# A change to a kernel

A Trainium2 kernel in raw Bass. Each change is traced through the code before it is run; then its result is given, and at the end why.

## The inputs

From the reference program:

~~~python
kernel_name = 'mk_cond_resid_d4_seqx_r8_717b29'
~~~

The reference program's inputs, by name, type and shape:

~~~text
x: float32 [32, 32, 512]
itok_B_0_15: int32 [32]
itok_B_0_2: int32 [32]
itok_B_3_7: int32 [32]
itok_Bx16_0_63: int32 [32, 16]
itok_B_207_1644: int32 [32]
L0_cond_weights: float32 [16, 32, 32]
L1_cond_W: float32 [512, 512]
L1_cond_lora_A: float32 [5, 512, 32]
L1_cond_lora_B_w: float32 [512, 32]
L2_cond_weight: float32 [8, 512, 512]
L3_cond_Wq: float32 [4096, 512]
L3_cond_Wk: float32 [1024, 512]
L3_cond_Wv: float32 [1024, 512]
L3_cond_Wo: float32 [512, 4096]
L3_cond_q_norm_w: float32 [128]
L3_cond_k_norm_w: float32 [128]
L3_cond_k_cache: float32 [64, 32, 8, 128]
L3_cond_v_cache: float32 [64, 32, 8, 128]
~~~

## The kernel

This version passes the check below. Parts that the changes do not touch are left out, as marked.

~~~python
from contextlib import ExitStack
import concourse.bass as bass
import numpy as np
from concourse import mybir
F32 = mybir.dt.float32
F32R = mybir.dt.float32r
I32 = mybir.dt.int32
ALU = mybir.AluOpType
ACT = mybir.ActivationFunctionType
AX_X = mybir.AxisListType.X
P = 128
BANK = 512
B, S, H = 32, 32, 512
TOK = B * S
TT = TOK // P
# ... lines 16 to 21 left out
D, HQ, HK = 128, 32, 8
REP = HQ // HK
QW = REP * D
WE = QW + 2 * D
QK = QW + D
PAGES, PS, NPP = 64, 32, 16
# ... lines 28 to 31 left out
QS = REP * S
PG = NPP + 1
# ... lines 34 to 36 left out
SCALE = float(1.0 / np.sqrt(D))
HALF = D // 2
# ... lines 39 to 44 left out
def f32(ap):
    return ap.bitcast(F32)
class Bench:
    def __init__(self, nc, ctx, prefix):
        self.nc, self.ctx, self.prefix = nc, ctx, prefix
    def sb(self, name, shape, dt=F32):
        return self.ctx.enter_context(self.nc.sbuf_tensor(f"{self.prefix}_{name}", shape, dt))
    def psum(self, name, shape):
        return self.ctx.enter_context(self.nc.psum_tensor(f"{self.prefix}_{name}", shape, F32))
    def sem(self, name):
        return self.ctx.enter_context(self.nc.semaphore(f"{self.prefix}_{name}"))
# ... lines 56 to 58 left out
    def sb(self, name, shape, dt=F32):
        size = -(-4 * int(np.prod(shape[1:])) // 32) * 32
        assert self.at + size <= self.end, (name, self.at + size - self.end)
        tile = self.nc.alloc_sbuf_tensor_at(f"{self.prefix}_{name}", shape, dt, offset=self.at)
        self.at += size
        return tile
def three_pass(pe, out, w_hi, w_lo, x_hi, x_lo, first, last):
    pe.matmul(out, w_lo, x_hi, start=first, stop=False)
    pe.matmul(out, w_hi, x_lo, start=False, stop=False)
    return pe.matmul(out, w_hi, x_hi, start=False, stop=last)
def stage_layers(nc, inp, ident, xT_hi, xT_lo, tabs, len_i, x, spare_a, spare_b, wn0, w_in, x3_d):
    with ExitStack() as ctx:
# ... lines 71 to 109 left out
        nw, nw_neg = (w1n[:, 3, i * 2 * D:(i + 1) * 2 * D].rearrange("p (a d) -> p a d", a=2) for i in range(2))
        ps = [m.psum(f"ps{i}", [P, BANK]) for i in range(8)]
# ... lines 112 to 167 left out
        BY_ACT, BY_DVE = (((1,), (1, 3), (1,), (1, 3)), ((1,), (1, 2), (1,), (1,))), (((0, 2, 3), (0, 2), (0, 2, 3), (0, 2)), ((0, 2), (0,), (0, 2), (0, 2)))
# ... lines 169 to 196 left out
        with nc.Block() as block:
# ... lines 198 to 233 left out
            def _(pool):
# ... lines 235 to 247 left out
                g.tensor_tensor(a_lo[:], a_n[:], f32(a_hi[:]), ALU.subtract).then_inc(a_split, 1)
# ... lines 249 to 252 left out
                g.tensor_scalar(bw_t[0:R, :], bw_n[:], 0.5, None, ALU.mult).then_inc(bw_ready, 1)
                pool.wait_ge(trig_done, 2)
                sin, cos = trig
                lo, hi = slice(0, HALF), slice(HALF, D)
                def table(i, half, values, weights):
                    w = weights.rearrange("p (a d) -> p a d", a=1).broadcast_to([P, TT, HALF])
                    g.tensor_tensor(tabs[:, i, :, half], values, w, ALU.mult)
# ... lines 260 to 265 left out
            def _(pe):
# ... lines 267 to 269 left out
                for n, u in enumerate(uses):
                    kind, i = u
                    bank = ps[n % 8]
# ... lines 273 to 285 left out
                    elif kind == "low":
# ... lines 287 to 290 left out
                        for k in range(KC):
                            t = three_pass(pe, bank[:, 0:LR], xT_hi[:, k, tok], xT_lo[:, k, tok], a_hi[:, k, :], a_lo[:, k, :],
# ... lines 293 to 297 left out
                    elif kind == "L1":
# ... lines 299 to 303 left out
                        for k in range(KC):
                            three_pass(pe, bank[:], xT_hi[:, k, tok], xT_lo[:, k, tok], w1_hi[:, k, :], w1_lo[:, k, :],
                                       k == 0, False)
                        end(u, pe.matmul(bank[:], low_t[:, i, :], bw_t[:], start=False, stop=True))
                    elif kind == "L2":
# ... lines 309 to 311 left out
                        for k in range(KC):
                            g = i * KC + k
                            pe.wait_ge(picked_act, picks_done(BY_ACT, g))
                            pe.wait_ge(picked_dve, picks_done(BY_DVE, g))
# ... lines 316 to 322 left out
            def _(act):
# ... lines 324 to 328 left out
                for t, last, block_of_w0, weights in blocks_of(W0_TILES["act"], state):
                    placed = act.activation(block_of_w0, weights, ACT.Copy)
                    if last:
# ... lines 332 to 338 left out
                for i, u in enumerate(uses):
                    bank, kind, j = ps[i % 8], *u
# ... lines 341 to 370 left out
            def _(dve):
# ... lines 372 to 383 left out
                def angles():
# ... lines 385 to 391 left out
                    link(v.tensor_scalar(pos[:], pos[:], base[:, 0:1], None, ALU.add))
                    for t in range(TT):
                        v.tensor_scalar(angle[:, t, :], inv[:], pos[:, t:t + 1], None, ALU.mult)
                    v.tensor_scalar(nw[:, 0, :], nw[:, 0, :], -SCALE * float(np.sqrt(D)), None, ALU.mult)
                    link(v.tensor_scalar(nw[:, 1, :], nw[:, 1, :], float(np.sqrt(D)), None, ALU.mult))
                    link(v.tensor_scalar(nw_neg, nw, -1.0, None, ALU.mult))
                def reduce(k, quarter, phase):
                    red = trig[k]
                    link(v.tensor_scalar(turns, angle, float(1.0 / (2.0 * np.pi)), quarter, ALU.mult, ALU.add))
                    link(v.tensor_scalar(turns, turns, MAGIC, None, ALU.add))
                    link(v.tensor_scalar(turns, turns, MAGIC, None, ALU.subtract))
                    link(v.scalar_tensor_tensor(red, turns, -TWO_PI_HI, angle, ALU.mult, ALU.add))
                    link(v.scalar_tensor_tensor(red, turns, -TWO_PI_LO, red, ALU.mult, ALU.add))
                    link(v.tensor_scalar(red, red, float(phase), PI_IN, ALU.add, ALU.min))
                    v.tensor_scalar(red, red, -PI_IN, None, ALU.max).then_inc(reduced, 1)
                def pick(g):
# ... lines 408 to 410 left out
                    for b in share_of(BY_DVE, g):
# ... lines 412 to 416 left out
                for t, last, block_of_w0, weights in blocks_of(W0_TILES["dve"], state):
                    placed = v.tensor_copy(block_of_w0, weights)
                    if last:
                        placed.then_inc(w0_placed["dve"], 1)
                for i, u in enumerate(uses):
                    bank, kind, j = ps[i % 8], *u
# ... lines 423 to 440 left out
                    if kind in ("L0", "L1", "L2"):
# ... lines 442 to 446 left out
                        v.tensor_tensor(x[:, j, :], x[:, j, :], bank[:], ALU.add).then_inc(x_new, 1)
                    if kind == "L2" and j + 1 < TT:
                        pick((j + 1) * KC + SLOTS - 1)
                    if u in split_no:
                        dve.wait_ge(split_hi, split_no[u])
                        t = slice(j * P, (j + 1) * P)
                        v.tensor_tensor(xT_lo[:, :, t], bank[:].rearrange("p (k t) -> p k t", k=KC), f32(xT_hi[:, :, t]),
                                        ALU.subtract).then_inc(split_lo, 1)
                    elif kind == "low":
                        if j < KC:
                            dve.wait_ge(w1_hi_done, j + 1)
                            v.tensor_tensor(w1_lo[:, j, :], w1n[:, j, :], f32(w1_hi[:, j, :]), ALU.subtract).then_inc(w1_lo_done, 1)
# ... lines 459 to 465 left out
                        v.scalar_tensor_tensor(own[:], lab_of[:], lab[:, j:j + 1], bank[:, 0:LR],
                                               ALU.is_equal, ALU.mult).then_inc(own_kept, 1)
                        dve.wait_ge(own_kept, j + 1)
                        v.tensor_reduce(low[:, j, 0:R], own[:].rearrange("p (l r) -> p r l", r=R), AX_X,
                                        ALU.add).then_inc(low_ready, 1)
# ... lines 471 to 489 left out
    src = inp["wqkv_t"][bass.ds(c, 1)].rearrange("a (k p) e -> p (a k) e", p=P)
    eng.dma_start(tile, src).then_inc(sem, 16)
SL = 8
WO = 2 * 4 * (HQ // SL) * H
def load_wo(eng, inp, s, tile, sem):
    w = HQ * D // SL
    eng.dma_start(tile[:], inp["wo_t"][s * w:(s + 1) * w].rearrange("(c p) o -> p c o", p=P)).then_inc(sem, 16)
def stage_project_attend_output(nc, inp, ident, xT_hi, xT_lo, tabs, wn0, w_in0, table, len_i, q0, kT0, vc0, first, size, at_room_b,
                         wo, wo_in, room_a, room_b, q_d, k_d, v_d, o_d, inv_d, x3_d, out_d):
    GROUP = 4
# ... lines 500 to 505 stand in the diff
        PA = (PG + 1) // 2
        KA, KB = PA * PS, (PG - PA) * PS
        PAD = 2 * KA
        ROWS = 4 * KC * TOK
        TABS = 4 * 4 * TT * D
        WT = 2 * 4 * KC * WE
        at_x, at_tabs = first, first + 2 * ROWS
        at_w1, at_w0 = at_tabs + TABS, at_tabs + TABS + WT
        at_wn1 = at_w0 + WT
        at_work = at_wn1 + WT // 2
        WORK = 4 * 2 * 4 * QK + 2 * 4 * BT * ST + 4 * 4 * D + 8 * 32
# ... lines 517 to 523 left out
        ta = [work.sb(f"ta{i}", [P, QK]) for i in range(2)]
        tb = [work.sb(f"tb{i}", [P, QK]) for i in range(2)]
        qn = [work.sb(f"qn{i}", [P, QK]) for i in range(2)]
        ss = [work.sb(f"ss{i}", [P, REP + 1]) for i in range(2)]
        rs = [work.sb(f"rs{i}", [P, REP + 1]) for i in range(2)]
        rstd = [work.sb(f"rstd{i}", [P, REP + 1]) for i in range(2)]
        power = work.sb("power", [P, REP + 1])
        floor = work.sb("floor", [P, REP + 1])
        qst = [work.sb(f"qst{i}", [P, BT, ST]) for i in range(2)]
        vst = [work.sb(f"vst{i}", [P, D]) for i in range(4)]
        free = Region(nc, "att", at_free, first + size - at_free)
        kT = [kT0, free.sb("kT1", [P, PG, HK, PS])]
        q = [q0, free.sb("q1", [P, HK, QS])]
        key_no = free.sb("key_no", [P, PAD])
        mask = [free.sb(f"mask{i}", [P, PAD]) for i in range(2)]
        neg = [free.sb(f"neg{i}", [P, PAD]) for i in range(2)]
        lens = free.sb("lens", [P, B])
        nmax = [free.sb(f"nmax{i}", [P, 1]) for i in range(2)]
        total = [free.sb(f"total{i}", [P, HK]) for i in range(2)]
        after_w0 = Region(nc, "att", at_w0, WT)
        k_hi = [after_w0.sb(f"k_hi{i}", [P, PG, PS], F32R) for i in range(SPLITS)]
        k_lo = [after_w0.sb(f"k_lo{i}", [P, PG, PS], F32R) for i in range(SPLITS)]
        pnT = [after_w0.sb(f"pnT{i}", [P, GROUP, P]) for i in range(2)]
        pn = [after_w0.sb(f"pn{i}", [P, GROUP, S]) for i in range(2)]
        vd = [after_w0.sb(f"vd{i}", [P, HK // GROUP, D]) for i in range(2)]
        after_wn1 = Region(nc, "att", at_wn1, WT // 2)
        q_hi = [after_wn1.sb(f"q_hi{i}", [P, GROUP, QS], F32R) for i in range(2)]
        q_lo = [after_wn1.sb(f"q_lo{i}", [P, GROUP, QS], F32R) for i in range(2)]
        pT = [after_wn1.sb(f"pT{i}", [P, NCH, P]) for i in range(2)]
        after_w1 = Region(nc, "att", at_w1, WT)
        vc = [vc0, after_w1.sb("vc1", [P, NCH, HK * D])]
# ... lines 555 to 559 left out
        CH = HQ * D // P
        Q = 4
# ... lines 562 to 564 left out
        WG = 2
# ... lines 566 to 573 left out
        after_kT1 = Region(nc, "out", at_free, 4 * PG * HK * PS)
        o_hi = [after_kT1.sb(f"o_hi{i}", [P, CQ, P], F32R) for i in range(2)]
        o_lo = [after_kT1.sb(f"o_lo{i}", [P, CQ, P], F32R) for i in range(2)]
        y = [q[1][:].rearrange("p h q -> p (h q)")[:, i * H:(i + 1) * H] for i in range(2)]
        GROUP_BYTES = 2 * PIECE
        at_prob = at_x + WO
        at_masks = at_free + 4 * (PG * HK * PS + HK * QS)
        places = [at_w1 - GROUP_BYTES] + [at_work + i * GROUP_BYTES for i in range(3)]
        places += [at_room_b, at_room_b + GROUP_BYTES, at_w0, at_w0 + GROUP_BYTES]
        places += [at_prob, at_wn1, at_masks, at_w0 + 2 * GROUP_BYTES]
        places += [at_w1, at_w1 + GROUP_BYTES, at_prob + GROUP_BYTES, at_prob + 2 * GROUP_BYTES]
        places = [Region(nc, "out", a, GROUP_BYTES) for a in places]
        wo_hi = [r.sb(f"wo_hi{g}", [P, WG, H], F32R) for g, r in enumerate(places)]
# ... lines 587 to 594 stand in the diff
        w_hi_done = m.sem("w_hi_done")
        w_lo_done = m.sem("w_lo_done")
        mm_done = m.sem("mm_done")
        q_squared = m.sem("q_squared")
        squared = m.sem("squared")
        k_roped = m.sem("k_roped")
        v_staged = m.sem("v_staged")
        roped = m.sem("roped")
# ... lines 603 to 608 stand in the diff
        stored = [m.sem(f"stored{i}") for i in range(2)]
        lens_ready = m.sem("lens_ready")
        k_in = [m.sem(f"k_in{i}") for i in range(2)]
        q_in = [m.sem(f"q_in{i}") for i in range(2)]
        v_in = [m.sem(f"v_in{i}") for i in range(2)]
        k_hi_done = m.sem("k_hi_done")
        q_hi_done = m.sem("q_hi_done")
        k_split = m.sem("k_split")
        k_split_first = m.sem("k_split_first")
        q_split = m.sem("q_split")
        v_act_in = [m.sem(f"v_act_in{i}") for i in range(2)]
        numbered = m.sem("numbered")
        padded = m.sem("padded")
# ... lines 622 to 624 left out
        maxed = m.sem("maxed")
        exped = m.sem("exped")
# ... lines 627 to 652 left out
        P_UNROLL = 2 * TT
        STORES, STORED_AT_FIRST = 3 * 16, 16
        UNITS = HK * TT
        SPLIT_AT = {0: 0, 1: 1, 3: 2, 4: 3}
        FIRST_SPLITS = {TT + 3: (0,), TT + 4: (1,), TT + 5: (2, 3)}
        def units_stored(it, j):
            return (it * (P_UNROLL // 2) + j // 2) * STORES + STORED_AT_FIRST
        def split_at(t, last_head):
            return t in SPLIT_AT and not last_head
        def loop(eng, body):
            last = HK // 2 - 1
            with eng.Fori(0, last) as it:
                for j in range(P_UNROLL):
                    body(it, j, False)
            for j in range(P_UNROLL):
                body(last, j, True)
        O_HI_AT, O_LO_AT = {13: 0, 14: 1}, {14: 0, 15: 1}
        W_HI_AT = {5: 0, 7: 1, 9: 2, 10: 3, 11: 4, 12: 5, 13: 6, 14: 7, 15: 8}
        W_LO_AT = {6: 0, 8: 1, 11: 3, 13: 5, 14: 6, 15: 7}
        W_LO_BY_POOL = (2, 4)
        HI_IN_TAIL, LO_IN_TAIL = 9, 8
        def lo_by_pool(groups):
            return sum(g < groups for g in W_LO_BY_POOL)
        def wait_lo(eng, groups):
            eng.wait_ge(w_lo, groups - lo_by_pool(groups))
            if lo_by_pool(groups):
                eng.wait_ge(w_lo_pool, lo_by_pool(groups))
# ... lines 680 to 685 stand in the diff
            load_new_keys(eng, q_d, k_d, b, q[slot], kT[slot], q_in[slot], k_in[slot])
            for j, page in enumerate(pages):
                load_key_page(eng, inp, kT[slot], j, page, k_in[slot])
        def load_new_values(eng, b, slot):
            eng.dma_start(vd[slot][:], v_d[bass.ds(b, 1)].rearrange("a (g h) s d -> (a h s) g d", g=HK // GROUP)
                          ).then_inc(v_in[slot], 16)
        def load_values(eng, b, slot, pages):
            load_new_values(eng, b, slot)
            for j in range(NPP - ACT_PAGES):
                load_value_page(eng, inp, vc[slot], j, pages[j], v_in[slot])
        def load_new(eng, b, slot):
            load_new_keys(eng, q_d, k_d, b, q[slot], kT[slot], q_in[slot], k_in[slot])
            load_new_values(eng, b, slot)
        with nc.Block() as block:
            @block.sync
            def _(sp):
                for s in range(2):
                    sp.sem_inc(stored[s], STORED_AT_FIRST)
# ... lines 704 to 706 left out
                def body(it, j, tail):
                    n, c, t, slot = it * P_UNROLL + j, it * 2 + j // TT, j % TT, j // TT
# ... lines 709 to 713 left out
                    if last_head and t == TT - 2:
                        sp.wait_ge(mm_done, UNITS)
                        for i in range(NPP - ACT_PAGES):
                            load_value_page(sp, inp, vc[1], i, pages1[i], v_in[1])
                    sp.wait_ge(q_staged, n + 3)
# ... lines 719 to 723 left out
                    sp.wait_ge(v_staged, n + 1)
# ... lines 725 to 733 left out
                        load_new(sp, 0, 0)
                        load_new(sp, 1, 1)
                pages0 = pages_of(nc, table, 0, 0, NPP, mybir.EngineType.SP)
                pages1 = pages_of(nc, table, 1, 0, NPP, mybir.EngineType.SP)
                for i in range(NPP):
                    load_key_page(sp, inp, kT[0], i, pages0[i], k_in[0])
                for i in range(NPP):
                    load_key_page(sp, inp, kT[1], i, pages1[i], k_in[1])
                for slot in range(2):
                    sp.sem_inc(o_stored[slot], 16)
# ... lines 744 to 749 stand in the diff
                        pages = pages_of(nc, table, b + 2, 0, NPP, mybir.EngineType.SP)
                        sp.wait_ge(q_split, (b + 1) * HK)
                        sp.wait_ge(k_split, (b + 1) * HK)
                        load_keys(sp, b + 2, slot, pages)
                        if tail and slot == 1:
                            for i in range(2):
                                load_wo(sp, inp, i, wo[i], wo_in[i])
                        sp.wait_ge(valued, (b + 1) * HK)
                        load_values(sp, b + 2, slot, pages)
                        sp.wait_ge(o_staged, (b + 1) * (HK // GROUP) + 2)
# ... lines 760 to 793 left out
                sp.wait_ge(k_split, (B - 1) * HK)
# ... lines 795 to 837 left out
                    sp.wait_ge(y_stored[s], 16 * (TT // 2))
            @block.gpsimd
            def _(pool):
                g = nc.gpsimd
                g.iota(key_no[:, 0:L], pattern=[[1, L]], base=0, channel_multiplier=0,
                       allow_small_or_imprecise_dtypes=True).then_inc(numbered, 1)
                g.memset(key_no[:, L:KEYS], -1.0).then_inc(numbered, 1)
                g.memset(key_no[:, KEYS:PAD], MASKED).then_inc(numbered, 1)
                g.memset(power[:], -0.5)
                g.memset(floor[:], D * EPS).then_inc(pool_step, 1)
# ... lines 848 to 871 stand in the diff
                        split(j, it * UNROLL + j)
                def output(it, i):
                    u, s = it * O_UNROLL + i, i % 2
                    pool.wait_ge(o_in[s], (it * (O_UNROLL // 2) + i // 2 + 1) * 16)
                    pool.wait_ge(inv_in[s], (it * (O_UNROLL // 2) + i // 2 + 1) * 16)
                    g.tensor_tensor(o_n[s], o_n[s], inv_rows[s], ALU.mult).then_inc(o_scaled, 1)
                def split_w_lo(c):
                    s = c * WG // CS
                    pool.wait_ge(w_hi, c + 1)
                    g.tensor_tensor(wo_lo[c][:], wo[s % 2][:, c * WG % CS:c * WG % CS + WG, :], f32(wo_hi[c][:]), ALU.subtract).then_inc(w_lo_pool, 1)
                for i, c in enumerate(W_LO_BY_POOL):
                    output(0, i)
                    split_w_lo(c)
                for i in range(len(W_LO_BY_POOL), O_UNROLL):
                    output(0, i)
                with pool.Fori(1, TT // 2) as it:
                    for i in range(O_UNROLL):
                        output(it, i)
# ... lines 890 to 905 stand in the diff
                    for c in range(NCH):
                        t = pe.transpose(bank[:, c * P:(c + 1) * P], p[:, c * P:(c + 1) * P], ident[:])
                    t.then_inc(turned, 1)
                def turn_new(j, group, bank):
                    pe.wait_ge(gathered, group + 1)
                    pe.transpose(bank[:, 0:P], pn[j // GROUP % 2][:].rearrange("p h t -> p (h t)"), ident[:]).then_inc(new_turned, 1)
                def turn_inv(half, bank):
                    pe.wait_ge(inverted, (half + 1) * B // 2 + 1)
                    pe.transpose(bank[:, P:2 * P], inv[:, half * P:(half + 1) * P], ident[:]).then_inc(inv_turned, 1)
                def values(j, n):
                    s, h = j // HK % 2, j % HK
                    cols = slice(h * D, (h + 1) * D)
# ... lines 918 to 925 left out
                              stop=True).then_inc(valued, GROUP)
                def multiply(j):
                    t, slot = j % TT, j // TT % 2
                    tok = slice(t * P, (t + 1) * P)
                    for out, cols in ((pps[j % 2][:, 0:QW], slice(0, QW)), (pps[j % 2][:, QW:WE], slice(QW, WE))):
                        for k in range(KC):
                            last = three_pass(pe, out, xT_hi[:, k, tok], xT_lo[:, k, tok], wt_hi[slot][:, k, cols],
                                              wt_lo[slot][:, k, cols], k == 0, k == KC - 1)
                    last.then_inc(mm_done, 1)
                pe.wait_ge(w_lo_done, KC)
# ... lines 936 to 956 stand in the diff
                        pe.wait_ge(v_staged, n + 1)
# ... lines 958 to 963 stand in the diff
                        o = ppt[:, h * P:(h + 1) * P]
                        last = pe.transpose(o, qn[j % 2][:, h * P:(h + 1) * P], ident[:])
                    last.then_inc(p_turned, 1)
                loop(pe, body)
                pe.wait_ge(exped, 2)
                turn(1, pt[bank_of(1)])
                pe.wait_ge(q_staged, UNITS + 2)
                def unit(it, j, tail):
                    n = it * UNROLL + j
                    b = it * 2 + j // HK
                    group = it * (UNROLL // GROUP) + j // GROUP
                    late = tail and j + 2 >= UNROLL
                    if j % GROUP == 0:
                        pe.wait_ge(o_staged, group + 1)
                    if j % HK == 0:
                        pe.wait_ge(v_in[j // HK], (it + 1) * (PG - ACT_PAGES) * 16)
                        pe.wait_ge(v_act_in[j // HK], (it + 1) * ACT_PAGES * 16)
                    values(j, n)
                    if not (tail and j + AHEAD >= UNROLL):
                        pe.wait_ge(maxed, n + 3)
                        scores(j + AHEAD, n + AHEAD, group + 1)
                    if j % GROUP == GROUP - 2:
                        pe.wait_ge(kept, n + 1)
                        turn_new(j, group, pt[new_bank_of(j)])
                        if tail and j + 1 in INV_AT:
                            turn_inv(INV_AT.index(j + 1), pt[new_bank_of(j)])
                    if j % GROUP == GROUP - 1:
                        new_values(j, group)
                    if not late:
                        x = j + 2
                        pe.wait_ge(exped, n + 3)
# ... lines 995 to 1000 left out
                        turn(x, pt[bank_of(x)])
                with pe.Fori(0, B // 2 - 1) as it:
                    for j in range(UNROLL):
                        unit(it, j, False)
                for j in range(UNROLL):
                    unit(B // 2 - 1, j, True)
                def output(it, i, tail):
                    u, q = it * O_UNROLL + i, i % Q
                    pe.wait_ge(o_lo_done, u + 1)
                    if isinstance(it, int) and i < Q:
                        wait_lo(pe, (q + 1) * CQ // WG)
                    if q == 0 and not (isinstance(it, int) and it == 0):
                        pe.wait_ge(summed, it * 2 + i // Q - 1)
                    for c in range(CQ):
                        w = q * CQ + c
                        last = three_pass(pe, py[i // Q], o_hi[i % 2][:, c, :], o_lo[i % 2][:, c, :], wo_hi[w // WG][:, w % WG, :],
                                          wo_lo[w // WG][:, w % WG, :], w == 0, w == CH - 1)
                    last.then_inc(unit_done, 1)
                for i in range(O_UNROLL):
                    output(0, i, False)
                with pe.Fori(1, TT // 2) as it:
                    for i in range(O_UNROLL):
                        output(it, i, False)
# ... lines 1024 to 1035 stand in the diff
                def q_part(g, it):
                    s, h = g * GROUP // HK % 2, g * GROUP % HK
                    return q[s][:, h:h + GROUP, :], q_hi[g % 2], q_lo[g % 2]
                def split_q_hi(g, it, group):
                    if not isinstance(group, int) or group >= 2:
                        dve.wait_ge(scored, (group - 1) * GROUP)
                    if g * GROUP % HK == 0:
                        dve.wait_ge(q_in[g * GROUP // HK % 2], (it + g * GROUP // UNROLL + 1) * 16)
                    src, hi, lo = q_part(g, it)
                    v.tensor_copy(hi[:], src).then_inc(q_hi_done, 1)
                def split_q_lo(g, it, group):
                    dve.wait_ge(q_hi_done, group + 1)
                    src, hi, lo = q_part(g, it)
                    v.tensor_tensor(lo[:], src, f32(hi[:]), ALU.subtract).then_inc(q_split, GROUP)
                def minimum(j, n, b):
                    dve.wait_ge(scored, n + 1)
                    if not isinstance(n, int) or n >= 2:
                        dve.wait_ge(exped, n - 1)
# ... lines 1054 to 1060 stand in the diff
                def invert(j, n, b):
                    s = j // HK % 2
                    dve.wait_ge(exped, n + 1)
                    v.reciprocal(inv[:, bass.ds(b * HK, HK)], total[s][:]).then_inc(inverted, 1)
                def keep(j, n):
                    dve.wait_ge(turned, n + 1)
# ... lines 1067 to 1073 stand in the diff
                                    ALU.subtract).then_inc(w_lo_done, 1)
                def clear_blocks():
                    for slot in range(2):
                        v.memset(pnT[slot][:], 0.0).then_inc(zeroed, 1)
                def first_masks():
                    dve.wait_ge(numbered, 3)
                    dve.wait_ge(lens_ready, 1)
                    for slot in range(2):
                        make_mask(slot, slot)
                def first_queries(group):
                    split_q_hi(group, 0, group)
                    split_q_lo(group, 0, group)
                for k in range(KC):
                    split_lo(k, 0, k + 1)
                def rope(j, n):
                    t, s = j % TT, j % 2
                    dve.wait_ge(mm_done, n + 1)
                    if not isinstance(n, int) or n >= 2:
                        dve.wait_ge(normed, n - 1)
                    q = pps[s][:, 0:QW].rearrange("p (h d) -> p h d", h=REP)
                    a = ta[s][:, 0:QW].rearrange("p (h d) -> p h d", h=REP)
                    b = tb[s][:, 0:QW].rearrange("p (h d) -> p h d", h=REP)
                    lo, hi = slice(0, HALF), slice(HALF, D)
                    k = pps[s][:, QW:QK]
                    v.tensor_tensor(ta[s][:, QW:QK], k, ck[:, t, :], ALU.mult)
                    v.tensor_tensor(tb[s][:, QW:QW + HALF], k[:, hi], sn_k[:, t, lo], ALU.mult)
                    v.tensor_tensor(tb[s][:, QW + HALF:QK], k[:, lo], sn_k[:, t, hi], ALU.mult).then_inc(k_roped, 1)
                    dve.wait_ge(q_squared, n + 1)
                    v.tensor_tensor(a, q, cq[:, t:t + 1, :].broadcast_to([P, REP, D]), ALU.mult)
                    v.tensor_tensor(b[:, :, lo], q[:, :, hi], sn_q[:, t:t + 1, lo].broadcast_to([P, REP, HALF]), ALU.mult)
                    v.tensor_tensor(b[:, :, hi], q[:, :, lo], sn_q[:, t:t + 1, hi].broadcast_to([P, REP, HALF]), ALU.mult).then_inc(roped, 1)
                    dve.wait_ge(squared, n + 1)
                    v.tensor_reduce(ss[s][:], sq[s][:].rearrange("p (h d) -> p h d", h=REP + 1), AX_X, ALU.add).then_inc(p_reduced, 1)
                rope(0, 0)
                rope(1, 1)
                def body(it, j, tail):
                    n, c, t, slot = it * P_UNROLL + j, it * 2 + j // TT, j % TT, j // TT
                    if split_at(t, tail and slot == 1):
                        k = SPLIT_AT[t]
                        split_lo(k, 1 - slot, (c + 1) * KC + k + 1)
                    if tail and j in FIRST_SPLITS:
                        for k in FIRST_SPLITS[j]:
                            split_k_lo(k)
                    if not (tail and j >= P_UNROLL - 2):
                        rope(j + 2, n + 2)
                    if tail and j == TT + 1:
                        clear_blocks()
                    if tail and j == TT + 2:
# ... lines 1122 to 1134 stand in the diff
                    v.tensor_tensor(wo_lo[c][:], wo[s % 2][:, c * WG % CS:c * WG % CS + WG, :], f32(wo_hi[c][:]), ALU.subtract).then_inc(w_lo, 1)
                def add_x3(t, s, round_of, first):
                    dve.wait_ge(unit_done, t * Q + Q)
                    dve.wait_ge(x3_in[s], (round_of + 1) * 16)
                    if not first:
                        dve.wait_ge(y_stored[s], round_of * 16)
                    v.tensor_tensor(y[s], x3[s], py[s], ALU.add).then_inc(summed, 1)
                def output(it, i, peeled):
                    u = it * O_UNROLL + i
                    dve.wait_ge(o_hi_done, u + 1)
                    src = o_n[i % 2].rearrange("p b (c t) -> p c b t", c=CQ)
                    dst = o_lo[i % 2][:].rearrange("p c (b t) -> p c b t", b=BT)
                    hi = f32(o_hi[i % 2][:]).rearrange("p c (b t) -> p c b t", b=BT)
                    v.tensor_tensor(dst, src, hi, ALU.subtract).then_inc(o_lo_done, 1)
                    if i == 1 and not peeled:
                        add_x3(it * 2 - 1, 1, it - 1, isinstance(it, int))
                    if i == Q + 1:
                        add_x3(it * 2, 0, it, peeled)
                def unit(it, j, tail):
                    n, g = it * UNROLL + j, j // GROUP + 2
                    group = it * (UNROLL // GROUP) + g
                    if not (tail and j + 3 >= UNROLL):
                        minimum(j + 3, n + 3, it * 2 + (j + 3) // HK)
                    if not (tail and j + 1 >= UNROLL):
                        keep(j + 1, n + 1)
                    if not (tail and g >= UNROLL // GROUP):
# ... lines 1161 to 1172 left out
                    if not tail and j % HK == HK - 4:
                        dve.wait_ge(maxed, n + 4)
                        make_mask(it * 2 + 2 + j // HK, j // HK)
                with dve.Fori(0, B // 2 - 1) as it:
                    for j in range(UNROLL):
                        unit(it, j, False)
                for j in range(UNROLL):
# ... lines 1180 to 1194 left out
            def _(act):
                act.sem_inc(q_staged, 2)
                act.sem_inc(o_staged, 2)
                act.sem_inc(new_turned, 1)
                act.sem_inc(inverted, 1)
# ... lines 1200 to 1202 left out
                def exps(j, n, b, group):
                    s, h = j // HK % 2, j % HK
                    if j % GROUP == 0 and (not isinstance(group, int) or group >= 2):
                        act.wait_ge(new_turned, group)
                    if h == 0 and (not isinstance(b, int) or b >= 2):
                        act.wait_ge(inverted, b)
                    act.wait_ge(maxed, n + 1)
                    act.activation(prob[j // GROUP % 2][:, j % GROUP, :], neg[j % 2][:, 0:KEYS], ACT.Exp, bias=nmax[j % 2][:, 0:1], scale=-1.0,
                                   accum_out=total[s][:, h:h + 1]).then_inc(exped, 1)
                def keep_new(j, group):
                    act.wait_ge(zeroed, 2)
                    act.wait_ge(new_turned, group + 2)
                    for h in range(GROUP):
                        r = slice(h * S, (h + 1) * S)
                        a = act.activation(pnT[j // GROUP % 2][r, h, :], pt[new_bank_of(j)][r, 0:P], ACT.Copy)
                    a.then_inc(new_kept, 1)
                def keep_inv(half, j):
                    act.wait_ge(inv_turned, half + 1)
                    act.activation(invT[:, half, :], pt[new_bank_of(j)][:, P:2 * P], ACT.Copy).then_inc(inv_kept, 1)
                def split_k(j, n, it):
                    if not isinstance(n, int) or n >= SPLITS:
                        act.wait_ge(scored, n - SPLITS + 1)
                    if j % HK == 0:
                        act.wait_ge(k_in[j // HK % 2], (it + j // UNROLL + 1) * 16 * PG)
                    act.activation(k_hi[j % SPLITS][:], kT[j // HK % 2][:, :, j % HK, :], ACT.Copy).then_inc(k_hi_done, 1)
                def v_read(it, j):
                    return units_stored(it, j - 2)
                def squares(it, j, n):
                    act.wait_ge(mm_done, n + 1)
                    if not isinstance(n, int) or n >= 2:
# ... lines 1233 to 1236 left out
                    if not isinstance(n, int) or n >= 4:
                        act.wait_ge(stored[j % 2], v_read(it, j))
                    act.activation(vst[j % 4][:], pps[j % 2][:, QK:WE], ACT.Copy).then_inc(v_staged, 1)
                squares(0, 0, 0)
                squares(0, 1, 1)
                def body(it, j, tail):
                    n, c, t, slot = it * P_UNROLL + j, it * 2 + j // TT, j % TT, j // TT
                    if split_at(t, tail and slot == 1):
                        if t == 0:
                            act.wait_ge(w_in[1 - slot], (it + 1 + slot) * 16)
                        k = SPLIT_AT[t]
                        act.activation(wt_hi[1 - slot][:, k, :], wn[1 - slot][:, k, :], ACT.Copy).then_inc(w_hi_done, 1)
                    if tail and j in FIRST_SPLITS:
                        for k in FIRST_SPLITS[j]:
# ... lines 1251 to 1256 stand in the diff
                    act.wait_ge(p_turned, n + 1)
                    act.wait_ge(stored[j % 2], units_stored(it, j))
                    q_src = ppt[:, 0:QW].rearrange("p (h b t) -> p b h t", h=REP, b=BT)
                    k_src = ppt[:, QW:QK].rearrange("p (b t) -> p b t", b=BT)
                    act.activation(qst[j % 2][:, :, 0:QS].rearrange("p b (h t) -> p b h t", h=REP), q_src, ACT.Copy)
# ... lines 1262 to 1268 stand in the diff
                    act.wait_ge(wo_in[s % 2], 16 * (s // 2 + 1))
                    if c == 6:
                        act.wait_ge(scored, B * HK)
                    if c == GROUPS - 1:
                        act.wait_ge(inv_stored, 32)
                    act.activation(wo_hi[c][:], wo[s % 2][:, c * WG % CS:c * WG % CS + WG, :], ACT.Copy).then_inc(w_hi, 1)
                def output(it, i):
                    u = it * O_UNROLL + i
                    act.wait_ge(o_scaled, u + 1)
                    if not isinstance(u, int) or u >= 2:
                        act.wait_ge(unit_done, u - 1)
                    if isinstance(u, int) and u == 0:
                        act.wait_ge(k_split, B * HK)
# ... lines 1282 to 1284 left out
                def unit(it, j, tail):
                    n = it * UNROLL + j
                    group = it * (UNROLL // GROUP) + j // GROUP
# ... lines 1288 to 1291 left out
                    if not (tail and j + 3 >= UNROLL):
                        exps(j + 3, n + 3, it * 2 + (j + 3) // HK, group + (j % GROUP + 3) // GROUP)
                    if not (tail and j + EARLY >= UNROLL):
                        split_k(j + EARLY, n + EARLY, it)
# ... lines 1296 to 1310 left out
                with act.Fori(0, B // 2 - 1) as it:
                    for j in range(UNROLL):
                        unit(it, j, False)
                for j in range(UNROLL):
# ... lines 1315 to 1325 left out
def program(nc, inp, out):
    x3_d = nc.dram_tensor("x3_scratch", [TT, P, H], F32).ap()
    q_d = nc.dram_tensor("q_scratch", [B, D, HK, QS], F32).ap()
    k_d = nc.dram_tensor("k_scratch", [B, D, HK * S], F32).ap()
    v_d = nc.dram_tensor("v_scratch", [B, HK, S, D], F32).ap()
    o_d = nc.dram_tensor("o_scratch", [B, D, HK * P], F32).ap()
    inv_d = nc.dram_tensor("inv_scratch", [B * HK, P], F32).ap()
    with ExitStack() as ctx:
        m = Bench(nc, ctx, "all")
        ident = m.sb("ident", [P, P])
        room_a = m.sb("room_a", [P, PG * HK * PS])
        at_room_b = nc.sbuf_base
        room_b = m.sb("room_b", [P, NCH * HK * D])
        x = room_a[:, 0:TT * H].rearrange("p (t h) -> p t h", t=TT)
        wn0 = room_b[:, 0:KC * WE].rearrange("p (k e) -> p k e", k=KC)
        kT0 = room_a[:].rearrange("p (j h t) -> p j h t", j=PG, h=HK)
# ... lines 1342 to 1346 left out
        with ExitStack() as early:
# ... lines 1348 to 1351 left out
            tabs = e.sb("tabs", [P, 4, TT, D])
# ... lines 1353 to 1361 left out
def inverse_frequencies():
    return (np.float32(1.0) / np.power(np.float32(THETA), np.arange(0, D, 2, dtype=np.float32) / np.float32(D))).astype(np.float32)
def laid_out(inputs):
    a = {n: np.asarray(inputs[n]) for n in INPUTS}
    heads = lambda n: a[n].reshape(HK, -1, H)
    rows = np.concatenate([heads("L3_cond_Wq"), heads("L3_cond_Wk"), heads("L3_cond_Wv")], axis=1)
    for n in ("L3_cond_Wq", "L3_cond_Wk", "L3_cond_Wv"):
        del a[n]
    a["wqkv_t"] = rows.transpose(0, 2, 1)
# ... lines 1371 to 1390 left out
~~~

## The check

Each version is built for the chip and then run in the instruction-level simulator with its race detector on. The run must end, and the outputs must be finite and agree with the reference within bounds. A version can fail by a data race, a semaphore race, a deadlock, NaN or inf, wrong values, a read of memory that it has not written, or a refusal by the build. The simulator fills memory that was never written with NaN and refuses most reads of bytes that still belong to an earlier tile.

## Change 1, to the kernel above

~~~diff
--- before.py
+++ after.py
@@ -500,6 +500,7 @@
     UNROLL = 2 * HK
     AHEAD = 4
     SPLITS = 4
+    BY_DVE = SPLITS + 1
     EARLY = 7
     with ExitStack() as ctx:
         m = Bench(nc, ctx, "pa")
@@ -587,8 +588,9 @@
         wo_lo = [r.sb(f"wo_lo{g}", [P, WG, H], F32R) for g, r in enumerate(places)]
         pair = [m.psum(f"pair{i}", [P, 2 * BANK]) for i in range(3)]
         pps, ppt = pair[0:2], pair[2]
-        ps = [pair[i][:].rearrange("p (a k) -> p a k", a=2) for i in range(2)]
-        pt = [m.psum(f"pt{i}", [P, BANK]) for i in range(2)]
+        pt_pair = m.psum("pt", [P, 2 * BANK])
+        first_ps, *ps = (a[:].rearrange("p (a k) -> p a k", a=2) for a in (pt_pair, *pair[0:2]))
+        pt = [pt_pair[:, i * BANK:(i + 1) * BANK] for i in range(2)]
         py = [pair[i][:, 0:BANK] for i in range(2)]
         po = [pair[2][:, i * BANK:(i + 1) * BANK] for i in range(2)]
         w_in = [w_in0, m.sem("w_in1")]
@@ -603,6 +605,7 @@
         p_reduced = m.sem("p_reduced")
         normed = m.sem("normed")
         pool_step = m.sem("pool_step")
+        last_added = m.sem("last_added")
         p_turned = m.sem("p_turned")
         q_staged = m.sem("q_staged")
         ids_in = m.sem("ids_in")
@@ -680,6 +683,13 @@
         INV_AT = (GROUP - 1, UNROLL - 1)
         def bank_of(j):
             return (j // GROUP * (GROUP + 1) + j % GROUP) % 2
+        LAST_STEP = (UNITS - 1) * 3 + 2
+        def heads_of(tile):
+            return tile[:].rearrange("p (h d) -> p h d", h=REP + 1)
+        def rows_of(tile):
+            return tile[:].rearrange("p (h a) -> p h a", a=1).broadcast_to([P, REP + 1, D])
+        def scores_of(j, n):
+            return first_ps if isinstance(n, int) and n == 0 else ps[(j + 1) % 2]
         def new_bank_of(j):
             return (j // GROUP * (GROUP + 1) + GROUP) % 2
         def load_keys(eng, b, slot, pages):
@@ -744,6 +754,7 @@
                 loop(sp, body)
                 for s in range(2):
                     sp.wait_ge(stored[s], UNITS // 2 * STORES + STORED_AT_FIRST)
+                sp.wait_ge(k_split_first, BY_DVE)
                 def batches(it, tail):
                     for slot in range(2):
                         b = it * 2 + slot
@@ -848,24 +859,28 @@
                 pool.wait_ge(pool_step, 1)
                 def body(it, j, tail):
                     n, s = it * P_UNROLL + j, j % 2
-                    pool.wait_ge(roped, n + 1)
-                    g.tensor_tensor(ta[s][:], ta[s][:], tb[s][:], ALU.add).then_inc(pool_step, 1)
+                    last = tail and j == P_UNROLL - 1
+                    if not last:
+                        pool.wait_ge(roped, n + 1)
+                        g.tensor_tensor(ta[s][:], ta[s][:], tb[s][:], ALU.add).then_inc(pool_step, 1)
                     pool.wait_ge(p_reduced, n + 1)
                     pool.wait_ge(q_staged, n + 1)
                     g.tensor_tensor(rs[s][:], ss[s][:], floor[:], ALU.add).then_inc(pool_step, 1)
+                    if last:
+                        pool.wait_ge(pool_step, LAST_STEP)
+                        g.tensor_tensor(rstd[s][:], rs[s][:], power[:], ALU.pow).then_inc(pool_step, 1)
+                        return
                     pool.wait_ge(pool_step, n * 3 + 3)
                     g.tensor_tensor(rstd[s][:], rs[s][:], power[:], ALU.pow).then_inc(pool_step, 1)
                     pool.wait_ge(pool_step, n * 3 + 4)
-                    r = rstd[s][:].rearrange("p (h a) -> p h a", a=1).broadcast_to([P, REP + 1, D])
-                    rows = lambda x: x[s][:].rearrange("p (h d) -> p h d", h=REP + 1)
-                    g.tensor_tensor(rows(qn), rows(ta), r, ALU.mult).then_inc(normed, 1)
+                    g.tensor_tensor(heads_of(qn[s]), heads_of(ta[s]), rows_of(rstd[s]), ALU.mult).then_inc(normed, 1)
                 loop(pool, body)
                 def split(j, n):
                     pool.wait_ge(k_hi_done, n + 1)
                     g.tensor_tensor(k_lo[j % SPLITS][:], kT[j // HK % 2][:, :, j % HK, :], f32(k_hi[j % SPLITS][:]),
                                     ALU.subtract).then_inc(k_split, 1)
-                pool.sem_inc(k_split, SPLITS)
-                for j in range(SPLITS, UNROLL):
+                pool.sem_inc(k_split, BY_DVE)
+                for j in range(BY_DVE, UNROLL):
                     split(j, j)
                 with pool.Fori(1, B // 2) as it:
                     for j in range(UNROLL):
@@ -890,16 +905,16 @@
             @block.tensor
             def _(pe):
                 def scores(j, n, group):
-                    i, x = j % 2, j % SPLITS
+                    s, x = scores_of(j, n), j % SPLITS
                     qh, ql = (a[j // GROUP % 2][:, j % GROUP, :] for a in (q_hi, q_lo))
                     if j % GROUP == 0:
                         pe.wait_ge(q_split, (group + 1) * GROUP)
-                    if isinstance(n, int) and n < SPLITS:
+                    if isinstance(n, int) and n < BY_DVE:
                         pe.wait_ge(k_split_first, n + 1)
                     else:
                         pe.wait_ge(k_split, n + 1)
-                    three_pass(pe, ps[i][:, 0, 0:KA], qh, ql, k_hi[x][:, 0:PA, :], k_lo[x][:, 0:PA, :], True, True)
-                    three_pass(pe, ps[i][:, 1, 0:KB], qh, ql, k_hi[x][:, PA:PG, :], k_lo[x][:, PA:PG, :],
+                    three_pass(pe, s[:, 0, 0:KA], qh, ql, k_hi[x][:, 0:PA, :], k_lo[x][:, 0:PA, :], True, True)
+                    three_pass(pe, s[:, 1, 0:KB], qh, ql, k_hi[x][:, PA:PG, :], k_lo[x][:, PA:PG, :],
                                True, True).then_inc(scored, 1)
                 def turn(j, bank):
                     p = prob[j // GROUP % 2][:, j % GROUP, :]
@@ -936,21 +951,6 @@
                 multiply(0)
                 multiply(1)
                 def body(it, j, tail):
-                    if tail and j == P_UNROLL - 2:
-                        pe.wait_ge(padded, 2)
-                        pe.wait_ge(roped, UNITS - 1)
-                        pe.wait_ge(v_staged, UNITS - 1)
-                        scores(0, 0, 0)
-                    if tail and j == P_UNROLL - 1:
-                        pe.wait_ge(roped, UNITS)
-                        pe.wait_ge(v_staged, UNITS)
-                        scores(1, 1, 0)
-                        pe.wait_ge(maxed, 1)
-                        scores(2, 2, 0)
-                        pe.wait_ge(exped, 1)
-                        turn(0, pt[bank_of(0)])
-                        pe.wait_ge(maxed, 2)
-                        scores(3, 3, 0)
                     n, c, t, slot = it * P_UNROLL + j, it * 2 + j // TT, j % TT, j // TT
                     if not (tail and j >= P_UNROLL - 2):
                         pe.wait_ge(roped, n + 1)
@@ -958,6 +958,21 @@
                         if t == TT - 2:
                             pe.wait_ge(w_lo_done, (c + 2) * KC)
                         multiply(j + 2)
+                    if tail and j == P_UNROLL - 3:
+                        pe.wait_ge(padded, 3)
+                        scores(0, 0, 0)
+                    if tail and j == P_UNROLL - 2:
+                        pe.wait_ge(roped, UNITS - 1)
+                        pe.wait_ge(v_staged, UNITS - 1)
+                        scores(1, 1, 0)
+                    if tail and j == P_UNROLL - 1:
+                        pe.wait_ge(roped, UNITS)
+                        pe.wait_ge(v_staged, UNITS)
+                        scores(2, 2, 0)
+                        pe.wait_ge(maxed, 2)
+                        scores(3, 3, 0)
+                        pe.wait_ge(exped, 1)
+                        turn(0, pt[bank_of(0)])
                     pe.wait_ge(normed, n + 1)
                     pe.wait_ge(q_staged, n + 2)
                     for h in range(REP + 1):
@@ -1024,12 +1039,12 @@
             @block.vector
             def _(dve):
                 v = nc.vector
-                for i in range(2):
-                    v.memset(ps[i][:, 1, KB:KA], 0.0).then_inc(padded, 1)
+                for a in (first_ps, *ps):
+                    v.memset(a[:, 1, KB:KA], 0.0).then_inc(padded, 1)
                 v.tensor_copy(lens[:], len_i[:]).then_inc(lens_ready, 1)
-                def smallest(j):
+                def smallest(j, n):
                     halves = [a.rearrange("p (a k) -> p a k", a=2) for a in (neg[j % 2][:], mask[j // HK % 2][:])]
-                    v.tensor_tensor_reduce(halves[0], halves[1], ps[j % 2][:, :, 0:KA], 1.0, 3.0e38,
+                    v.tensor_tensor_reduce(halves[0], halves[1], scores_of(j, n)[:, :, 0:KA], 1.0, 3.0e38,
                                            ALU.add, ALU.min, nmax[j % 2][:]).then_inc(maxed, 1)
                 def make_mask(b, slot):
                     v.tensor_scalar(mask[slot][:], key_no[:], lens[:, bass.ds(b, 1)], MASKED, ALU.is_ge, ALU.mult).then_inc(masked, 1)
@@ -1054,7 +1069,7 @@
                     if j % HK == 0:
                         dve.wait_ge(masked, b + 1)
                     dve.sem_inc(may_reduce, 1)
-                    smallest(j)
+                    smallest(j, n)
                 def gather(j, n):
                     dve.wait_ge(exped, n + 1)
                     v.tensor_copy(pn[j // GROUP % 2][:], prob[j // GROUP % 2][:, :, L:KEYS]).then_inc(gathered, 1)
@@ -1067,7 +1082,7 @@
                     v.tensor_copy(pT[j % 2][:], pt[bank_of(j)][:].rearrange("p (c q) -> p c q", c=NCH)).then_inc(kept, 1)
                 def split_k_lo(n):
                     dve.wait_ge(k_hi_done, n + 1)
-                    v.tensor_tensor(k_lo[n][:], kT[0][:, :, n, :], f32(k_hi[n][:]), ALU.subtract).then_inc(k_split_first, 1)
+                    v.tensor_tensor(k_lo[n % SPLITS][:], kT[0][:, :, n, :], f32(k_hi[n % SPLITS][:]), ALU.subtract).then_inc(k_split_first, 1)
                 def split_lo(k, slot, done):
                     dve.wait_ge(w_hi_done, done)
                     v.tensor_tensor(wt_lo[slot][:, k, :], wn[slot][:, k, :], f32(wt_hi[slot][:, k, :]),
@@ -1122,13 +1137,21 @@
                         first_masks()
                     if tail and j == TT + 3:
                         first_queries(0)
+                    if tail and j == TT + 4:
+                        first_queries(1)
+                    if tail and j == P_UNROLL - 3:
+                        v.tensor_tensor(ta[1][:], ta[1][:], tb[1][:], ALU.add).then_inc(last_added, 1)
+                        minimum(0, 0, 0)
                     if tail and j == P_UNROLL - 2:
-                        minimum(0, 0, 0)
+                        minimum(1, 1, 0)
+                        dve.wait_ge(pool_step, LAST_STEP + 1)
+                        dve.wait_ge(q_staged, n + 2)
+                        dve.wait_ge(last_added, 1)
+                        v.tensor_tensor(heads_of(qn[1]), heads_of(ta[1]), rows_of(rstd[1]), ALU.mult).then_inc(normed, 1)
                 loop(dve, body)
-                minimum(1, 1, 0)
-                first_queries(1)
                 keep(0, 0)
                 minimum(2, 2, 0)
+                split_k_lo(SPLITS)
                 def split_w_lo(c):
                     s = c * WG // CS
                     dve.wait_ge(w_hi, c + 1)
@@ -1251,6 +1274,10 @@
                             split_k(k, k, 0)
                     if not (tail and j >= P_UNROLL - 2):
                         squares(it, j + 2, n + 2)
+                    if tail and j == P_UNROLL - 3:
+                        act.activation(nmax[0][:], power[:, 0:1], ACT.Exp)
+                    if tail and j == P_UNROLL - 2:
+                        split_k(SPLITS, SPLITS, 0)
                     if tail and j == P_UNROLL - 1:
                         exps(0, 0, 0, 0)
                         exps(1, 1, 0, 0)
@@ -1262,7 +1289,7 @@
                     act.activation(qst[j % 2][:, :, QS:ST], k_src, ACT.Copy).then_inc(q_staged, 1)
                 loop(act, body)
                 exps(2, 2, 0, 0)
-                for i in range(SPLITS, EARLY):
+                for i in range(BY_DVE, EARLY):
                     split_k(i, i, 0)
                 def split_w(c):
                     s = c * WG // CS
~~~

### Trace

1. Hunks in order.
- `BY_DVE = SPLITS + 1` = 5, a local name in this stage.
- PSUM: `pt_pair` replaces two `pt` tiles; `first_ps` is a two-bank view of it; `pt[i]` are its halves.
- New semaphore `last_added`.
- Helpers: `LAST_STEP` = 63*3+2 = 191, `heads_of`, `rows_of`, `scores_of`.
- SP: waits `k_split_first` 5 before the batch loop.
- Pool: the last unit (n=63) drops its `ta` add and its `qn` multiply; `k_split` is seeded with 5, and splits start at 5.
- PE: scores go to `scores_of`; scores(0) moves to tail j=13, scores(1) to j=14, scores(2), scores(3), turn(0) to j=15.
- DVE: three pad memsets; `smallest` takes n; `split_k_lo` uses `n % SPLITS`; queries of group 1 at j=12; at j=13 the `ta[1]` add and `minimum(0)`; at j=14 `minimum(1)` and the `qn[1]` multiply; `split_k_lo(4)` after the loop.
- ACT: at j=13 an Exp of `power[:, 0:1]` into `nmax[0]`; at j=14 `split_k(4)`; later splits start at 5.

2. PSUM. Three pairs of two banks plus `pt_pair` of two make eight banks, as before. QW=512 and WE=768, so `pps` uses columns 0:256 of its second bank. PA=9, KA=288, KB=256, and the pad 256:288 lies outside that. `first_ps` gets its own pad memset, and PE waits `padded` 3 before scores(0). No PE write in the printed projection loop goes to `pt` earlier. This closes.

3. Bank reuse. scores_of gives n=0 -> `first_ps`, n=1 -> ps[0], n=2 -> ps[1], n=3 -> ps[0]. scores(1) overwrites `pps[0]`, whose last tile is n=62: the waits `roped` 63 and `v_staged` 63 cover it. scores(2) overwrites `pps[1]`, tile 63, behind `roped` 64 and `v_staged` 64. scores(3) reuses ps[0] behind `maxed` 2. turn(0) overwrites bank 0 of `pt_pair` after `exped` 1, which needs `maxed` 1, so smallest(0) has read it. In the steady loop scores(n+4) reuses the bank of n+2 behind `maxed, n + 3`. UNROLL=16 keeps the parity the same in Python and at run time. Closed by those waits.

4. Five splits by DVE. ACT's `split_k(4)` waits `scored` 1 and rewrites k_hi[0]; `split_k_lo(4)` waits `k_hi_done` 5 and rewrites k_lo[0], so both follow scores(0). PE takes n=4 from `k_split_first` 5. Pool's seed of 5 and its first split(5) behind `k_hi_done` 6 bring `k_split` to 6, which is what scores(5) waits for. SP's new wait covers the DVE read of kT[0] that the seed would hide. The counts agree.

5. Pool's last unit. `pool_step` starts at 1 and grows by 3 a unit, so it is 190 entering n=63. The `rs` add makes it 191 = LAST_STEP; the power makes it 192, which is DVE's `LAST_STEP + 1`. DVE's `q_staged, n + 2` with n=62 is 64, the count Pool used for n=63 (n+1). Deadlock is tested: Pool's 192 needs `p_reduced` 64 (DVE rope(63), issued at j=13) and `q_staged` 64 (ACT body j=13). ACT body 13 needs `p_turned` 62 from PE's own body 13, after scores(0), whose q and k splits DVE issued at j=11. `minimum(1)` needs scores(1), which needs PE to finish body 13: normed 62, from Pool. No cycle appears.

6. `normed` now has two producers. Pool gives 63 with `qn` of n=62, then DVE gives 64. DVE waits `pool_step` 192, raised by Pool instructions issued after that multiply. Whether the late increment shows that the multiply has landed rests on Pool's completion order; the Trainium skill's GPSIMD page says that consecutive Pool instructions are no barrier between the cores. PE's wait for 63 could then in principle be met by DVE's increment. This is a possible fault only.

7. DVE's moved add: `v.tensor_tensor(ta[1][:], ta[1][:], tb[1][:], ALU.add)` follows rope(63), whose last `tb` write carries `.then_inc(roped, 1)`. Between them stand `dve.wait_ge(squared, n + 1)` and one `tensor_reduce`. Is the read after write ordered? Before the change Pool waited `roped, n + 1`; that wait went with the removed code, and DVE has no wait on `roped`. `squared` comes from ACT; the lines that would show what ACT waits for inside `squares` are left out. DVE raises `roped` after its wait for `q_squared`, and PE's scores(0), which follows, only needs `roped` 62. The skill's VectorE page says that the DRAIN does not make a same-engine read after write safe and that a semaphore is what counts, though it measured one intervening DVE op to remove the staleness. On the silicon the value is probably right; for a checker that asks for an ordering it is suspect. By contrast the multiply at j=14 has its own `last_added` wait.

8. ACT's dummy Exp: `act.activation(nmax[0][:], power[:, 0:1], ACT.Exp)`. The read of `power` is safe: ACT has seen `p_turned`, which follows `normed`, which follows Pool's wait on `pool_step` 1. The write goes to `nmax[0]`. The other writer is `smallest(0, 0)`, whose accumulator output is `nmax[j % 2][:]` with j=0, at DVE's tail j=13. Which is first, and what orders them?

9. What DVE has waited for before smallest(0): rope(63) waits `mm_done` 64, `normed` 62, `q_squared` 64, `squared` 64; `minimum(0)` waits `scored` 1 and `masked` 1, and n=0 skips the `exped` wait. On ACT, `squares(it, j + 2, n + 2)` is squares(63) and comes before the Exp. Its increments `q_squared` and `squared` belong to instructions earlier than the `vst` copy, and the Exp comes after that copy with no increment of its own. So `squared` 64 says nothing about the Exp.

10. The other path is through PE. scores(0) at j=13 waits `roped` 62, `v_staged` 62 inside the block with multiply(15), `padded` 3, `q_split` 4 and `k_split_first` 1. `v_staged` 62 is ACT's tile 61, staged at ACT body 11; `k_split_first` 1 goes back to ACT's split_k(0), also body 11. `normed` 62 goes back to Pool's `q_staged` 62, ACT body 59-48 = 11. `masked` is DVE's own. The first ACT increment after the Exp is in body 13's tail, `q_staged` 64, and DVE waits for it only at j=14, after smallest(0).

11. The reverse order is tested: ACT first waits for `maxed` 1 in exps(0) at j=15, after the Exp. So nothing puts the Exp after smallest(0) either. Two engines write the same [128, 1] bytes with no order between them. If ACT is held at `stored` for the `vst` copy, the Exp can land after the minimum, and exps(0) would use a wrong bias. This is a write-write race on SBUF.

12. Remaining places. `first_queries(1)` at j=12 writes q_hi[1] and q_lo[1] over wn1, whose last splits are at tail j=0 to 4 on ACT and DVE; closed. `qn[1]`'s earlier reader, transposes of n=61, is behind `q_staged` 64; closed.

13. Ranking. The pair on `nmax[0]` is unordered on every schedule and is met at tail j=13. The `ta[1]`/`tb[1]` read behind no wait is of the same kind and falls just before it. The `normed` double producer is only possible. Counts, banks and waits otherwise agree, so no hang is expected. The forecast is a data race reported by the race detector.

Verdict before the run: it fails with a data race (chance of passing: 10 in 100).

### Result

The version failed with a data race.

~~~text
RaceCondition: Single-core race (core 0)
READ(prj_ta1_2435) without proper synchronization with prior op WRITE(prj_ta1_2435) which is DVE instruction #672, but this READ is only synchronized with DVE instructions through #671.
Prior Instruction I-7453 : DVE TensorTensor wait:S[pa_q_squared]>=64 out=[dt.float32@prj_ta1_2435_set:[[640, 128], [1, 512]]] in=[dt.float32@pa_pair1_set:[[1024, 128], [1, 512]], dt.float32@early_tabs_set+896:[[4096, 128], [0, 4], [1, 128]]] op=AluOpType.mult 
Current Instruction I-7458 : DVE TensorTensor out=[dt.float32@prj_ta1_2435_set:[[640, 128], [1, 640]]] in=[dt.float32@prj_ta1_2435_set:[[640, 128], [1, 640]], dt.float32@prj_tb1_2437_set:[[640, 128], [1, 640]]] op=AluOpType.add  update:S[pa_last_added]++1
~~~

## Trying a fix

Step 7 found it: instruction I-7458 adds `ta[1]` without waiting for `roped` 64, so DVE #672, I-7453, stays unordered; #671 is the last one covered. Steps 9 to 11 leave `nmax[0]` unordered, and step 6 the two producers of `normed`. Each needs an order or another target.

~~~diff
--- before.py
+++ after.py
@@ -1141,4 +1141,5 @@
                         first_queries(1)
                     if tail and j == P_UNROLL - 3:
+                        dve.wait_ge(roped, UNITS)
                         v.tensor_tensor(ta[1][:], ta[1][:], tb[1][:], ALU.add).then_inc(last_added, 1)
                         minimum(0, 0, 0)
@@ -1148,4 +1149,5 @@
                         dve.wait_ge(q_staged, n + 2)
                         dve.wait_ge(last_added, 1)
+                        dve.wait_ge(normed, UNITS - 1)
                         v.tensor_tensor(heads_of(qn[1]), heads_of(ta[1]), rows_of(rstd[1]), ALU.mult).then_inc(normed, 1)
                 loop(dve, body)
@@ -1276,5 +1278,5 @@
                         squares(it, j + 2, n + 2)
                     if tail and j == P_UNROLL - 3:
-                        act.activation(nmax[0][:], power[:, 0:1], ACT.Exp)
+                        act.activation(total[1][:, 0:1], power[:, 0:1], ACT.Exp)
                     if tail and j == P_UNROLL - 2:
                         split_k(SPLITS, SPLITS, 0)
~~~

`roped` 64 comes from the last `tb` write of rope(63), already issued, so the wait cannot deadlock. The early Exp now writes `total[1]`, which only ACT fills again at unit 8, after `p_turned` 63 has ordered the Exp. Pool reaches `normed` 63 without the final DVE multiply, so that wait is free of a cycle. The remaining risk is a further race in left-out lines, or in the moved scores, that the first message hid. Chance of passing: 77 in 100.

The patched version failed with a data race.

~~~text
RaceCondition: Single-core race (core 0)
READ(att_k_lo0_2470) without proper synchronization with prior op WRITE(att_k_lo0_2470) which is DVE instruction #685, but this READ is only synchronized with DVE instructions through #684.
Prior Instruction I-7479 : DVE TensorTensor wait:S[pa_k_hi_done]>=5 out=[dt.float32r@att_k_lo0_2470_set:[[544, 128], [1, 544]]] in=[dt.float32@all_room_a_set+128:[[4352, 128], [256, 17], [1, 32]], dt.float32@att_k_hi0_2466_set:[[544, 128], [1, 544]]] op=AluOpType.subtract  update:S[pa_k_split_first]++1
Current Instruction I-5872 :  PE Matmult out=[dt.float32@pa_pair1_set:[[1024, 128], [1, 288]]] in=[dt.float32r@att_k_lo0_2470_set:[[544, 128], [1, 288]], dt.float32r@att_q_hi1_2481_set:[[512, 128], [1, 128]]] start_tensor_calc=False stop_tensor_calc=False tile_size=(128, 128) tile_position=(0, 0) 
~~~

### A second try, on top of the first

The first fault is gone: the run passes I-7458 and shows another race that it hid. I-7479, DVE #685, is `split_k_lo(4)`; it writes `k_lo[0]` after `k_hi_done` 5. I-5872 is PE's read of it in scores(4), whose target `ps[1]` is `pair[1]`. That call comes from `unit(it, 0, False)` inside `pe.Fori(0, B // 2 - 1)`, where `n` is a runtime value. `isinstance(n, int)` is therefore false and the branch waits for `k_split` 5, which `pool.sem_inc(k_split, BY_DVE)` has already supplied. Raising the seed and the bound from `SPLITS` to `BY_DVE` set this off: units 0 to 3 were the ones called in Python. PE has to see `k_split_first` 5 once, before its loop. This keeps the split on DVE.

~~~diff
--- before.py
+++ after.py
@@ -984,4 +984,5 @@
                 turn(1, pt[bank_of(1)])
                 pe.wait_ge(q_staged, UNITS + 2)
+                pe.wait_ge(k_split_first, BY_DVE)
                 def unit(it, j, tail):
                     n = it * UNROLL + j
~~~

The fifth increment belongs to I-7479 itself, so PE's loop then starts after `k_lo[0]` is written. DVE reaches it after `turned` 1 and `scored` 3, and ACT gives `k_hi_done` 5 at tail j=14; all of that precedes the new wait, so no cycle arises. Units from 5 on wait for Pool's real increments. A later race hidden by this one remains possible, though the other reuse waits agree. Chance of passing: 84 in 100.

The patched version passed the check.

The pass confirms that the three waits and the new target suffice together; nothing was run on a chip. It proves no hunk alone. The last patch cures the `k_lo[0]` race and keeps the fifth split on DVE, but holds `values(0)` too until `k_split_first` 5. Another place is Pool, before `pool.sem_inc(k_split, BY_DVE)`. "Each needs an order or another target" is unproven for `normed`: `pool_step` 192 already follows Pool's multiply in queue order.

## Why change 1 failed

Rule, from the message and the Trainium skill's VectorE page: for the checker a read after write on VectorE needs a wait or an explicit drain; queue order is not enough. Before the change the add ran on Pool behind `pool.wait_ge(roped, n + 1)`, which covered both of its inputs.

The second fault has its own rule: a count seeded without a wait for the work that it stands for proves nothing about that work, so either the seed must wait for the work or each reader must be ordered after it in another way. Before the change the seed was 4, and the fifth count was the real increment of Pool's `split(4, 4)`.

On a chip this pair is probably harmless: the same page measured that one intervening DVE op removes the stale read, and three stand here. That covers the measured forms only. The `nmax[0]` write pair, which the message does not name, is a separate matter.

The trace in hindsight. Step 7 holds the first cause: "DVE has no wait on `roped`". Step 13 led instead with `nmax[0]`, though it placed the `ta[1]` read "just before it", and that is the one the run met. Recounted: UNITS 64, LAST_STEP 191, `pool_step` 192, `q_staged` 64 and 62, `v_staged` 62 all hold. Step 4 is false where it says "PE takes n=4 from `k_split_first` 5"; the run of the first try met that race. Step 13's statement that the waits otherwise agree falls with it.

The `nmax[0]` race of steps 8 to 11 was not run on its own; the patched version lacks it, since the Exp writes `total[1]`. For step 6's two producers of `normed`, the patched version makes DVE wait for 63 before it gives 64, so the second increment is ordered after those that PE's wait counts. Step 7 left its point open because lines of `squares` are left out; step 9 rests on those lines for where `q_squared` and `squared` are raised.

To carry over. When an instruction moves from another engine onto the engine that produces its operands, check that the semaphore wait moves with it: queue order on VectorE does not order a read after a write for the checker. When a seed grows, check which branch each reader takes, in Python and inside the runtime loop.
